# A change to a kernel

A Trainium2 kernel in Tile for eight cores. Each change is traced through the code before it is run; then its result is given, and at the end why.

## The inputs

From the reference program:

~~~python
kernel_name = 'mk_macaron_d1_jaxref_r4_709d52'
~~~

The reference program's inputs, by name, type and shape, before any split over the cores:

~~~text
L0_attn_hidden_states: bfloat16 [1, 2048, 512]
L0_attn_Wq: bfloat16 [512, 768]
L0_attn_Wk: bfloat16 [512, 768]
L0_attn_Wv: bfloat16 [512, 768]
L0_attn_Wa: bfloat16 [512, 6]
L0_attn_Wb: bfloat16 [512, 6]
L0_attn_Wg: bfloat16 [512, 768]
L0_attn_Wo: bfloat16 [768, 512]
L0_attn_conv_q: bfloat16 [768, 4]
L0_attn_conv_k: bfloat16 [768, 4]
L0_attn_conv_v: bfloat16 [768, 4]
L0_attn_rms_w: bfloat16 [128]
L0_ffn_gate_w: bfloat16 [8, 512]
L0_ffn_gate_b: bfloat16 [8]
L0_ffn_bias: bfloat16 [8]
L0_ffn_w1: bfloat16 [8, 352, 512]
L0_ffn_b1: bfloat16 [8, 352]
L0_ffn_w2: bfloat16 [8, 512, 352]
L0_ffn_b2: bfloat16 [8, 512]
~~~

## The kernel

This version passes the check below. Parts that the changes do not touch are left out, as marked.

~~~python
import math
from contextlib import ExitStack
import ml_dtypes
import numpy as np
import concourse.bass as bass
from concourse import mybir
from concourse.libnrt import PhysicalAddress
from concourse.replica_groups import get_dma_mask_from_physical, logical_to_physical_core_id
FP32 = mybir.dt.float32
BF16 = mybir.dt.bfloat16
U32 = mybir.dt.uint32
ACT = mybir.ActivationFunctionType
ALU = mybir.AluOpType
ENG = mybir.EngineType
NC = 8
T = 256
D = 512
E = 8
H = 352
EH = E * H
NJ = EH // 128
NB = NJ // 2
W1P = ((0, 2), (2, 6), (6, 11))
W2P = ((0, 6), (6, 11))
MAGIC = 12582912.0
EPS = 1e-5
MESH = ("core_a", "core_b", "hbm")
def input_shard_spec():
    return {
        "L0_attn_hidden_states": (None, MESH, None),
        "L0_ffn_w1": ("hbm", None, ("core_a", "core_b")),
        "L0_ffn_w2": ("hbm", ("core_a", "core_b"), None),
    }
def _consts():
    bf = ml_dtypes.bfloat16
    sel = np.zeros((128, 3, 2, 128), np.float32)
    for i in range(3):
        for h in range(2):
            cols = slice(64 * h, 64 * h + 64)
            sel[2 * i + h, i, 0, cols] = 1.0
            sel[32 + 2 * i + h, i, 0, cols] = 1.0
            sel[64 + 2 * i + h, i, 1, cols] = 1.0
    selE = np.zeros((8, 2, 128), np.float32)
    for e in range(E):
        selE[e, e // 4, 32 * (e % 4) : 32 * (e % 4) + 32] = 1.0
    cf = np.zeros((128, 144), np.float32)
    cf[:, 0:128] = np.eye(128)
    pp = np.arange(128) % 64
    inv = (1.0 / 10000.0 ** ((2.0 * pp).astype(np.float32) / np.float32(128))).astype(np.float32)
    cf[:, 128] = (inv.astype(np.float64) / (2 * math.pi)).astype(np.float32)
    cf[:, 129] = math.pi / 2
    cf[:, 130] = EPS
    cf[:, 131] = -0.5
    cf[:, 136:144] = np.arange(8)
    carry = np.zeros((NC, 128, 16), np.float32)
    halo = np.zeros((NC, 24, 3), np.float32)
# ... lines 57 to 66 left out
    idb[64:128, 257] = 1.0
    return idb.astype(bf), sel.astype(bf), selE.astype(bf), cf, carry, halo.astype(bf)
def kernel(tc, ins, outs):
    nc = tc.nc
# ... lines 71 to 80 left out
    with ExitStack() as es:
        cst = es.enter_context(tc.tile_pool(name="cst", bufs=1))
        wp = es.enter_context(tc.tile_pool(name="wp", bufs=1))
        act = es.enter_context(tc.tile_pool(name="act", bufs=1))
        wk = es.enter_context(tc.tile_pool(name="wk", bufs=2))
        ps = es.enter_context(tc.tile_pool(name="ps", bufs=4, space=bass.MemoryType.PSUM))
        pst = es.enter_context(tc.tile_pool(name="pst", bufs=2, space=bass.MemoryType.PSUM))
        psy = es.enter_context(tc.tile_pool(name="psy", bufs=1, space=bass.MemoryType.PSUM))
        wes = ExitStack()
        raww = wes.enter_context(tc.tile_pool(name="raww", bufs=1))
        w1T = [wp.tile([128, 8, b - a, 128], BF16, name=f"w1T{a}") for a, b in W1P]
        w2T = [wp.tile([128, 8, b - a, 128], BF16, name=f"w2T{a}") for a, b in W2P]
        hbuf = cst.tile([24, D], BF16, name="hbuf")
        cbuf = [cst.tile([128, 8, 3 * n], FP32, name=f"cbuf{n}") for n in (2, 1)]
        every = act.tile([128, 7, 2, D], BF16, name="every")
        cce = ExitStack()
        cc = cce.enter_context(
            tc.collective(replica_groups=[list(range(8))], shared_outs=[t[:] for t in w1T + w2T] + [hbuf[:], cbuf[0][:], cbuf[1][:]], sems=8)
        )
        s_w1, s_w2, s_halo, s_carry = cc.sems[0:3], cc.sems[3:5], cc.sems[5], cc.sems[6:8]
        es.enter_context(tc.manual_schedule(engines={ENG.PE, ENG.Pool, ENG.DVE, ENG.Activation}))
        x0 = act.tile([128, 2, D], BF16, name="x0")
        xv = x_d[0].rearrange("(t p) d -> p t d", p=128)
        w1o = raww.tile([128, NB, 128], BF16, name="w1o")
        w1v = g("ffn_w1")[:, :, :].rearrange("e h d -> (e h) d").rearrange("(p j) d -> p j d", j=NB)
        idt = cst.tile([128, 258], BF16, name="idt")
        ident = idt[:, 0:128]
        nident = idt[:, 128:256]
        blk2 = idt[:, 256:258]
        w2o = raww.tile([128, 4, H], BF16, name="w2o")
        gw_n = cst.tile([8, D], BF16, name="gw_n")
        gb = cst.tile([128, 2, 8], BF16, name="gb")
        b1n = cst.tile([128, 2, NB], BF16, name="b1n")
        b2 = cst.tile([128, D], BF16, name="b2")
        cf = cst.tile([128, 144], FP32, name="cf")
        selE = cst.tile([128, 2, 128], BF16, name="selE")
        cmz = cst.tile([128, 2, 128], BF16, name="cmz")
        wz = cst.tile([128, 512], BF16, name="wz")
# ... lines 119 to 127 left out
        nhalf = cst.tile([128, 1], FP32, name="nhalf")
        nc.gpsimd.memset(nhalf[:], -0.5)
        nc.gpsimd.memset(b2[:], 0.0)
        nc.sync.dma_start(out=gw_n[:], in_=g("ffn_gate_w")[:, :])
        nc.sync.dma_start(out=gb[:, 0], in_=g("ffn_gate_b")[:].rearrange("(o e) -> o e", o=1).to_broadcast([128, 8]))
# ... lines 133 to 137 left out
        wab = cst.tile([128, 2, 4, 6], BF16, name="wab")
        cw = cst.tile([128, 3, 3, 2, 4], BF16, name="cw")
        rw = cst.tile([128, 2], BF16, name="rw")
        hsel = cst.tile([24, 3], BF16, name="hsel")
        cmask = cst.tile([128, 16], FP32, name="cmask")
        sel = cst.tile([128, 3, 2, 128], BF16, name="sel")
# ... lines 144 to 149 left out
        for b in range(2):
            nc.sync.dma_start(out=rw[64 * b : 64 * b + 64], in_=g("attn_rms_w")[:].rearrange("(p e) -> p e", e=2))
        nc.sync.dma_start(out=sel[:], in_=sel_d[:, :, :, :])
        nc.sync.dma_start(out=idt[:, 128:258], in_=id_d[:, 128:258])
        pid = nc.sync.partition_id()
        nc.sync.dma_start(out=hsel[:], in_=halo_d[bass.ds(pid, 1), :, :].rearrange("o p k -> p (o k)"))
        nc.sync.dma_start(out=cmask[:], in_=carry_d[bass.ds(pid, 1), :, :].rearrange("o p k -> p (o k)"))
        dum = cst.tile([8, 4], BF16, name="dum")
        nc.scalar.activation(dum[:, 0:1], wz[0:8, 0:1], ACT.Silu)
        class LN:
            def __init__(self, xin):
                self.xin = xin
            def bn(self):
                self.st = wk.tile([128, 6], FP32, tag="st", name="st")
                nc.vector.bn_stats(self.st[:], self.xin)
            def rest(self):
                self.mv = wk.tile([128, 2], FP32, tag="mv", name="mv")
                nc.vector.bn_aggr(self.mv[:], self.st[:])
                ve = wk.tile([128, 1], FP32, tag="ve", name="ve")
                nc.vector.tensor_scalar_add(ve[:], self.mv[:, 1:2], EPS)
                self.rs = wk.tile([128, 1], FP32, tag="rs", name="rs")
                nc.gpsimd.tensor_tensor(out=self.rs[:], in0=ve[:], in1=nhalf[:], op=ALU.pow)
            def rest_act(self):
                self.mv = wk.tile([128, 2], FP32, tag="mv", name="mv")
                nc.vector.bn_aggr(self.mv[:], self.st[:])
                sd = wk.tile([128, 1], FP32, tag="sd", name="sd")
                nc.scalar.activation(sd[:], self.mv[:, 1:2], ACT.Sqrt, bias=cf[:, 130:131])
                self.rs = wk.tile([128, 1], FP32, tag="rs", name="rs")
                nc.vector.reciprocal(self.rs[:], sd[:])
            def stats(self):
                self.bn()
                self.rest()
            def negate(self):
                self.nm = wk.tile([128, 1], FP32, tag="nm", name="nm")
                nc.vector.tensor_scalar(out=self.nm[:], in0=self.mv[:, 0:1], scalar1=-1.0, scalar2=None, op0=ALU.mult)
            def apply_act(self, xn):
                nb = wk.tile([128, 1], FP32, tag="nb", name="nb")
                nc.gpsimd.tensor_mul(nb[:], self.nm[:], self.rs[:])
                nc.scalar.activation(xn, self.xin, ACT.Identity, scale=self.rs[:, 0:1], bias=nb[:, 0:1])
            def apply(self, xn):
                nc.vector.tensor_scalar(
                    out=xn, in0=self.xin, scalar1=self.mv[:, 0:1], scalar2=self.rs[:, 0:1], op0=ALU.subtract, op1=ALU.mult
                )
        def split_hl(y, hi, lo):
            nc.scalar.copy(hi, y)
            nc.vector.tensor_sub(lo, y, hi)
        def transpose_tile(xn, dst, eng=nc.vector.tensor_copy):
            p = pst.tile([128, 1024], BF16, tag="pt", name="pt")
            for k in range(4):
                nc.tensor.transpose(p[:, k * 128 : (k + 1) * 128], xn[:, k * 128 : (k + 1) * 128], ident)
            eng(dst, p[:, 0:512].rearrange("p (k t) -> p k t", k=4))
        w1s = [raww.tile([128, b - a, 128], BF16, name=f"w1s{a}") for a, b in W1P]
        w2s = [raww.tile([128, b - a, 128], BF16, name=f"w2s{a}") for a, b in W2P]
        w2of = w2o[:].rearrange("p e h -> p (e h)")
        def share(src, own, pieces, n, eng, dst, sem):
            lo, hi = pieces[n]
            p = pst.tile([128, 1024], BF16, tag="pt", name="pt")
            for j in range(lo, hi):
                nc.tensor.transpose(p[:, (j - lo) * 128 : (j - lo + 1) * 128], src(j), ident)
            eng(own[n][:], p[:, 0 : 128 * (hi - lo)].rearrange("p (j d) -> p j d", d=128))
            inc = cc.remote_dma_broadcast_einops(dst[n][:], own[n][:], remote_sem=sem[n], repeat="R p j f -> S p R j f")
            cc.wait_inc(sem[n], inc, acquire=[dst[n][:]])
        def share_w1(n, eng):
            share(lambda j: w1o[:, j], w1s, W1P, n, eng, w1T, s_w1)
        def share_w2(n, eng):
            share(lambda j: w2of[:, j::NB], w2s, W2P, n, eng, w2T, s_w2)
        def w1block(n, k):
            j, half = n // 2, n % 2
            for t, (a, b) in zip(w1T, W1P):
                if a <= j < b:
                    return t[:, 2 * k + half, j - a]
        def w2block(n, q):
            j, half = n // 2, n % 2
            for t, (a, b) in zip(w2T, W2P):
                if a <= j < b:
                    return t[:].rearrange("p (q h) j d -> p q h j d", h=2)[:, q, half, j - a]
        gwT = cst.tile([128, 4, 8], BF16, name="gwT")
        b1T = cst.tile([128, 2, NB], FP32, name="b1T")
        def prep_small():
            p_ = pst.tile([128, 1024], BF16, tag="pt", name="pt")
            for k in range(4):
                nc.tensor.transpose(p_[:, k * 8 : k * 8 + 8], gw_n[:, k * 128 : (k + 1) * 128], ident[0:8, 0:8])
            nc.vector.tensor_copy(out=gwT[:].rearrange("p k e -> p (k e)"), in_=p_[:, 0:32])
        class Gate:
            def scores(self, xnT):
                sc = ps.tile([128, 2, 8], FP32, tag="ps", name="sc")
                for t in range(2):
                    for k in range(4):
                        nc.tensor.matmul(
                            sc[:, t], lhsT=xnT[:, k, t * 128 : (t + 1) * 128], rhs=gwT[:, k], start=(k == 0), stop=(k == 3)
                        )
                self.sc = sc
            def pick(self):
                s = wk.tile([128, 2, 8], FP32, tag="s", name="s")
                nc.vector.tensor_add(s[:], self.sc[:], gsum[:].unsqueeze(1).to_broadcast([128, 2, 8]))
                m8 = wk.tile([128, 2, 8], FP32, tag="m8", name="m8")
                i8 = wk.tile([128, 2, 8], U32, tag="i8", name="i8")
                for t in range(2):
                    nc.vector.max(m8[:, t], s[:, t])
                dd = wk.tile([128, 2, 1], FP32, tag="dd", name="dd")
                nc.vector.tensor_sub(dd[:], m8[:, :, 0:1], m8[:, :, 1:2])
                self.th = wk.tile([128, 2, 1], FP32, tag="th", name="th")
# ... lines 252 to 255 left out
            def onehot(self):
                idf = wk.tile([128, 2, 2], FP32, tag="idf", name="idf")
                nc.vector.tensor_copy(out=idf[:], in_=self.i8[:, :, 0:2])
                self.eq = wk.tile([128, 2, 2, 8], FP32, tag="eq", name="eq")
# ... lines 260 to 265 left out
                self.gg = wk.tile([128, 2, 2], FP32, tag="gg", name="gg")
# ... lines 267 to 270 left out
            def weigh(self):
                em = wk.tile([128, 2, 2, 8], FP32, tag="em", name="em")
                nc.vector.tensor_mul(em[:], self.eq[:], self.gg[:].unsqueeze(3).to_broadcast([128, 2, 2, 8]))
                nc.vector.tensor_add(cmz[:, :, 0:8], em[:, :, 0], em[:, :, 1])
            def comb(self):
                self.combT = wk.tile([128, T], BF16, tag="combT", name="combT")
                p = ps.tile([128, 1024], BF16, tag="ps", name="pc")
                for t in range(2):
                    nc.tensor.transpose(p[:, t * 128 : (t + 1) * 128], cmz[:, t], ident)
                nc.vector.tensor_copy(out=self.combT[:], in_=p[:, 0:256])
                self.cbt = act.tile([128, 2, T], BF16, tag="cbt", name="cbt")
            def bcast(self):
                p = ps.tile([128, 2, T], FP32, tag="ps", name="pb")
                for u in range(2):
                    nc.tensor.matmul(p[:, u], lhsT=selE[:, u], rhs=self.combT[:], start=True, stop=True)
                nc.vector.tensor_copy(out=self.cbt[:], in_=p[:])
        def scale_h(h, cbt, j):
            nc.vector.tensor_mul(h[:, 2 * j : 2 * j + 2], h[:, 2 * j : 2 * j + 2], cbt[:])
        phs = {}
        def up_mm(j, xnT, s=slice(0, T)):
            if j not in phs:
                phs[j] = ps.tile([128, 2, T], FP32, tag="ps", name="ph")
            for u in range(2):
                for k in range(4):
                    nc.tensor.matmul(
                        phs[j][:, u, s], lhsT=w1block(2 * j + u, k), rhs=xnT[:, k, s], start=(k == 0), stop=(k == 3)
                    )
        def up_act(j, h):
            p = phs.pop(j)
            for u in range(2):
                nc.scalar.activation(h[:, 2 * j + u], p[:, u], ACT.Silu, bias=b1T[:, u, j : j + 1])
        def down(t, h, y, lo, hi):
            for n in range(lo, hi):
                nc.tensor.matmul(
                    y[:], lhsT=h[:, n, t * 128 : (t + 1) * 128], rhs=w2block(n, slice(0, 4)), start=False, stop=(n == NJ - 1)
                )
        def bias(t, combT, y, first):
            nc.tensor.matmul(y[:], lhsT=combT[:, t * 128 : (t + 1) * 128], rhs=b2[:], start=first, stop=False)
        def warm(n):
            p = pst.tile([128, 512], FP32, tag="pt", name="pwarm")
            for _ in range(n):
                nc.tensor.matmul(p[:], lhsT=wz[:, 0:128], rhs=wz[:], start=True, stop=True)
        def warm_in(n):
            p = ps.tile([128, 512], FP32, tag="ps", name="pwarm")
            for _ in range(n):
                nc.tensor.matmul(p[:], lhsT=wz[:, 0:128], rhs=wz[:], start=True, stop=True)
        def send(oc, n, t, c):
            for arm in tc.SwitchCoreId([ENG.Pool], n=256):
# ... lines 319 to 321 left out
                if rank == 0:
                    oc.wait_entry_barrier(synchronizes=[every[:, :, t, c]])
                    oc.wait_inc(oc.sems[n], sum(bin(m).count("1") for m in masks[1:]), acquire=[every[:, :, t, c]])
                    continue
                dst = PhysicalAddress.from_phys(peers[0], node_id=arm.node_id_4)
# ... lines 327 to 334 left out
        xnT = act.tile([128, 4, T], BF16, tag="xnT", name="xnT")
        xn = [wk.tile([128, D], BF16, tag="xn", name="xn") for t in range(2)]
        h = act.tile([128, NJ, T], BF16, tag="h", name="h")
# ... lines 338 to 348 left out
        yt = [psy.tile([128, D], FP32, tag=f"y{t}", name=f"y{t}") for t in range(2)]
# ... lines 350 to 364 left out
        gsum = cst.tile([128, 8], FP32, name="gsum")
        nc.vector.tensor_add(gsum[:], gb[:, 0], gb[:, 1])
        def ldw(nm):
            t = wp.tile([128, 4, 768], BF16, name=nm)
            nc.gpsimd.dma_start(out=t[:], in_=g("attn_" + nm)[:, :].rearrange("(k p) c -> p k c", p=128))
            return t
        wk_, wq, wv, wg = ldw("Wk"), ldw("Wq"), ldw("Wv"), ldw("Wg")
        wo = wp.tile([128, 3, 2, D], BF16, name="wo")
# ... lines 373 to 394 left out
        cwf = cst.tile([128, 12, 4], FP32, name="cwf")
# ... lines 396 to 399 left out
        diag = wp.tile([128, 12, 4, 128], BF16, name="diag")
# ... lines 401 to 409 left out
        wabx = cst.tile([128, 4, 128], BF16, name="wabx")
# ... lines 411 to 414 left out
        zer = cst.tile([64, T], BF16, name="zer")
        nc.gpsimd.memset(zer[:], 0.0)
        cmT = cst.tile([128, T], BF16, name="cmT")
        nc.gpsimd.memset(cmT[:], 0.0)
        ca = cst.tile([128, 6, 9], FP32, name="ca")
        cd = cst.tile([128, 6, 9], FP32, name="cd")
        nc.gpsimd.memset(ca[:], 0.0)
        nc.gpsimd.memset(cd[:], 0.0)
        rwf = cst.tile([128, 2], FP32, name="rwf")
        nc.gpsimd.tensor_copy(out=rwf[:], in_=rw[:])
        wes.close()
        att = es.enter_context(tc.tile_pool(name="att", bufs=1, reuse_waits="tile"))
        xT = att.tile([128, 4, T + 3], BF16, name="xT")
        xn2 = att.tile([128, 2, D], BF16, name="xn2")
        x1h = act.tile([128, 2, D], BF16, name="x1h")
        x1l = act.tile([128, 2, D], BF16, name="x1l")
        y0, y1 = yt
        bias(1, gt.combT, y1, False)
        bias(0, gt.combT, y0, False)
        down(1, h, y1, 0, NJ)
        ln = LN(y1[:])
        ln.stats()
        ln.negate()
        ln.apply_act(xn2[:, 1])
        inc = cc.remote_dma_broadcast_einops(
            hbuf[:], xn2[125:128, 1], remote_sem=s_halo, repeat="R p f -> S (R p) f"
        )
        cc.wait_inc(s_halo, inc, acquire=[hbuf[:]])
        down(0, h, y0, 0, 16)
        transpose_tile(xn2[:, 1], xT[:, :, 3 + 128 : 3 + 256])
        split_hl(y1[:], x1h[:, 1], x1l[:, 1])
        down(0, h, y0, 16, NJ)
        ln = LN(y0[:])
        ln.stats()
        raw = att.tile([128, 12, T + 3], BF16, name="raw")
        srcs = [c for i in range(3) for c in ((wk_, 256 * i), (wq, 256 * i), (wv, 256 * i), (wv, 256 * i + 1))]
        def proj(grp, lo, hi, eng):
            p = ps.tile([128, 512], FP32, tag="ps", name="pr")
            n = hi - lo
            pv = p[:, 0 : 3 * n].rearrange("p (c n) -> p c n", c=3)
            for u in range(3):
                w, off = srcs[3 * grp + u]
                end = 256 * (off // 256 + 1)
                for k in range(4):
                    nc.tensor.matmul(pv[:, u], lhsT=w[:, k, off:end:2], rhs=xT[:, k, lo:hi], start=(k == 0), stop=(k == 3))
            dst = raw[:, 3 * grp : 3 * grp + 3, lo:hi]
            if eng == "act":
                nc.scalar.copy(dst, pv)
            else:
                nc.vector.tensor_copy(out=dst, in_=pv)
        sg = att.tile([128, 3, 2, T], BF16, name="sg")
        def gate(i, t):
            s = slice(128 * t, 128 * t + 128)
            p = ps.tile([128, 2, 128], FP32, tag="ps", name="pg")
            for e in range(2):
                for k in range(4):
                    nc.tensor.matmul(
                        p[:, e],
                        lhsT=wg[:, k, 256 * i + e : 256 * (i + 1) : 2],
                        rhs=xT[:, k, 3 + 128 * t : 131 + 128 * t],
                        start=(k == 0),
                        stop=(k == 3),
                    )
            nc.scalar.activation(sg[:, i, :, s], p[:], ACT.Silu)
        split_hl(y0[:], x1h[:, 0], x1l[:, 0])
        proj(0, 131, 259, "act")
        proj(1, 131, 259, "act")
        ln.apply(xn2[:, 0])
        proj(2, 131, 259, "act")
        gate(0, 1)
        transpose_tile(xn2[:, 0], xT[:, :, 3:131])
        proj(3, 131, 259, "act")
        p = ps.tile([128, 4, 4], FP32, tag="ps", name="phl")
        for k in range(4):
            nc.tensor.matmul(p[:, k, 0:3], lhsT=hbuf[:, k * 128 : (k + 1) * 128], rhs=hsel[:], start=True, stop=True)
        nc.vector.tensor_copy(out=xT[:, :, 0:3], in_=p[:, :, 0:3])
        gate(1, 1)
        csb = att.tile([128, 3, 2, T], BF16, name="csb")
        pk = [att.tile([128, 3 * n], FP32, name=f"pk{n}") for n in (2, 1)]
        rs_ = {}
        hh = act.tile([128, NJ * T], BF16, tag="h", name="hh")
        mm = hh[:, 0 : 12 * T].rearrange("p (m i e t) -> p m i e t", m=2, i=3, e=2)
        loc = att.tile([128, 3, 2, T], FP32, name="loc")
        vv = att.tile([128, 3, 2, T], BF16, name="vv")
        def conv(c, p, start, stop):
            for k in range(4):
                nc.tensor.matmul(
                    p, lhsT=diag[:, c, k], rhs=raw[:, c, k : k + T], start=start and k == 0, stop=stop and k == 3
                )
        def angle(i):
            p = ps.tile([128, 512], FP32, tag="ps", name="pd")
            conv(4 * i, p[:, 0:T], True, False)
            conv(4 * i + 1, p[:, 0:T], False, True)
            u = wk.tile([128, T], FP32, tag="u", bufs=3, name="u")
            nc.scalar.activation(u[:], p[:, 0:T], ACT.Copy, scale=cf[:, 128:129])
            return u
        def reduce_angle(i, u):
            kk = wk.tile([128, T], FP32, tag="kk", name="kk")
            nc.vector.tensor_scalar_add(kk[:], u[:], MAGIC)
            r = wk.tile([128, T], FP32, tag="r", bufs=3, name="r")
            nc.vector.scalar_tensor_tensor(
                out=r[:], in0=kk[:], scalar=MAGIC, in1=u[:], op0=ALU.subtract, op1=ALU.subtract
            )
            rs_[i] = r
        def trig(i):
            r = rs_[i]
            ra = wk.tile([128, T], FP32, tag="ra", name="ra")
            nc.scalar.activation(ra[:], r[:], ACT.Abs)
            nc.scalar.activation(csb[:, i, 1], r[:], ACT.Sin, scale=-2 * math.pi)
            nc.scalar.activation(csb[:, i, 0], ra[:], ACT.Sin, scale=-2 * math.pi, bias=cf[:, 129:130])
        def vconv(i):
            p = ps.tile([128, 2, T], FP32, tag="ps", name="pv")
            for e in range(2):
                conv(4 * i + 2 + e, p[:, e], True, True)
            return p
        def mix(i):
            for m in range(2):
                nc.vector.tensor_mul(mm[:, m, i], vv[:, i], csb[:, i, m].unsqueeze(1).to_broadcast([128, 2, T]))
        def write(i):
            p = ps.tile([128, 2, T], FP32, tag="ps", name="pw")
            nc.tensor.matmul(p[:, 0], lhsT=ident, rhs=mm[:, 0, i, 0], start=True, stop=False)
            nc.tensor.matmul(p[:, 0], lhsT=nident, rhs=mm[:, 1, i, 1], start=False, stop=True)
            nc.tensor.matmul(p[:, 1], lhsT=ident, rhs=mm[:, 0, i, 1], start=True, stop=False)
            nc.tensor.matmul(p[:, 1], lhsT=ident, rhs=mm[:, 1, i, 0], start=False, stop=True)
            return p
        def scan(i, p, a, es_=(0, 1)):
            for e in es_:
                nc.vector.tensor_tensor_scan(loc[:, i, e], a[:, 0], p[:, e], initial=0.0, op0=ALU.mult, op1=ALU.add)
        def decay(i, tag):
            p = psy.tile([128, 2, T], FP32, tag=tag, name="pdc")
            nc.tensor.matmul(p[:, 0], lhsT=sel[:, i, 0], rhs=abT[:], start=True, stop=True)
            nc.tensor.matmul(p[:, 1], lhsT=sel[:, i, 1], rhs=abT[:], start=True, stop=True)
            be = wk.tile([128, T], BF16, tag="be", bufs=3, name="be")
            nc.scalar.copy(be[:], p[:, 1])
            a = wk.tile([128, 1, T], FP32, tag="alS", bufs=3, name="alS")
            nc.scalar.copy(a[:, 0], p[:, 0])
            return a, be
        def strength(i, p, be):
            nc.vector.tensor_mul(vv[:, i], p[:], be[:].unsqueeze(1).to_broadcast([128, 2, T]))
        for e in range(2):
            nc.gpsimd.tensor_scalar(out=wo[:, :, e], in0=wo[:, :, e], scalar1=rwf[:, e : e + 1], scalar2=None, op0=ALU.mult)
        proj(0, 0, 131, "act")
        pab = ps.tile([128, T], FP32, tag="ps", name="pab")
        for k in range(4):
            nc.tensor.matmul(pab[:], lhsT=wabx[:, k], rhs=xT[:, k, 3:], start=(k == 0), stop=(k == 3))
        th = att.tile([128, T], FP32, name="tha")
        nc.scalar.activation(th[:], pab[:], ACT.Tanh, scale=0.5)
        proj(1, 0, 131, "act")
        al32 = att.tile([128, T], FP32, name="al32")
        nc.vector.tensor_scalar(out=al32[:], in0=th[:], scalar1=0.5, scalar2=0.5, op0=ALU.mult, op1=ALU.add)
        abT = att.tile([128, T], BF16, name="abT")
        nc.vector.tensor_copy(out=abT[:], in_=al32[:])
        nc.vector.tensor_sub(abT[32:64], al32[32:64], abT[32:64])
        u0 = angle(0)
        proj(2, 0, 131, "act")
        d0, be0 = decay(0, "y1")
        reduce_angle(0, u0)
        cum32 = att.tile([64, T], FP32, name="cum32")
        nc.vector.tensor_tensor_scan(cum32[:], al32[0:64], zer[:], initial=1.0, op0=ALU.mult, op1=ALU.add)
        trig(0)
        nc.vector.tensor_copy(out=cmT[0:64], in_=cum32[:])
        nc.gpsimd.tensor_sub(cmT[32:64], cum32[32:64], cmT[32:64])
        v0 = vconv(0)
        u1 = angle(1)
        strength(0, v0, be0)
        mix(0)
        proj(3, 0, 131, "act")
        reduce_angle(1, u1)
        w0 = write(0)
        trig(1)
        d1, be1 = decay(1, "y0")
        scan(0, w0, d0)
        v1 = vconv(1)
        u2 = angle(2)
        strength(1, v1, be1)
        mix(1)
        d2, be2 = decay(2, "y1")
        v2 = vconv(2)
        pc3 = pst.tile([128, 512], FP32, tag="pt", name="pc3")
        for i in range(3):
            nc.tensor.matmul(pc3[:, i : i + 1], lhsT=sel[:, i, 0], rhs=cmT[:, T - 1 : T], start=True, stop=True)
        reduce_angle(2, u2)
        w1_ = write(1)
        trig(2)
        nc.scalar.copy(pk[0][:, 4:6], pc3[:, 0:2])
        nc.scalar.copy(pk[1][:, 2:3], pc3[:, 2:3])
        strength(2, v2, be2)
        scan(1, w1_, d1, (0,))
        mix(2)
        scan(1, w1_, d1, (1,))
        gate(2, 1)
        gate(0, 0)
        w2_ = write(2)
        locv = loc[:].rearrange("p i e t -> p (i e) t")
        def share_tail(g):
            lo, hi = ((0, 4), (4, 6))[g]
            nc.vector.tensor_copy(out=pk[g][:, 0 : hi - lo], in_=locv[:, lo:hi, T - 1])
            inc = cc.remote_dma_broadcast_einops(cbuf[g][:], pk[g][:], remote_sem=s_carry[g], repeat="R p f -> S p R f")
            cc.wait_inc(s_carry[g], inc, acquire=[cbuf[g][:]])
        share_tail(0)
        scan(2, w2_, d2)
        gate(1, 0)
        gate(2, 0)
        share_tail(1)
        pal = []
        def decays(lo, hi):
            pa = ps.tile([128, 2, T], FP32, tag="ps", name="pcm")
            for i in range(lo, hi):
                nc.tensor.matmul(pa[:, i - lo], lhsT=sel[:, i, 0], rhs=cmT[:], start=True, stop=True)
                pal.append(pa[:, i - lo])
        decays(0, 2)
        decays(2, 3)
        nc.scalar.activation(dum[:, 1:2], sg[0:8, 2, 1, 0:1], ACT.Sqrt, scale=0.0)
        yo = []
        for t in range(2):
            y = psy.tile([128, D], FP32, tag=f"y{t}", name=f"yo{t}")
            nc.tensor.matmul(y[:], lhsT=ident, rhs=x1h[:, t], start=True, stop=False)
            nc.tensor.matmul(y[:], lhsT=ident, rhs=x1l[:, t], start=False, stop=False)
            yo.append(y)
        warm(1)
        cr = att.tile([128, 6, 9], FP32, name="cr")
        def state(g):
            lo, hi = ((0, 4), (4, 6))[g]
            n = hi - lo
            nc.vector.tensor_mul(
                cd[:, lo:hi, 1:9],
                cbuf[g][:, :, 0:n].rearrange("p r c -> p c r"),
                cmask[:, 0:8].unsqueeze(1).to_broadcast([128, n, 8]),
            )
            nc.vector.tensor_tensor(
                out=ca[:, lo:hi, 1:9].rearrange("p (i e) r -> p i e r", e=2),
                in0=cbuf[g][:, :, n : n + n // 2].rearrange("p r c -> p c r").unsqueeze(2).to_broadcast([128, n // 2, 2, 8]),
                in1=cmask[:, 8:16].unsqueeze(1).unsqueeze(1).to_broadcast([128, n // 2, 2, 8]),
                op=ALU.max,
            )
            nc.vector.tensor_tensor_scan(
                cr[:, lo:hi].rearrange("p c r -> p (c r)"),
                ca[:, lo:hi].rearrange("p c r -> p (c r)"),
                cd[:, lo:hi].rearrange("p c r -> p (c r)"),
                initial=0.0,
                op0=ALU.mult,
                op1=ALU.add,
            )
        ot = att.tile([128, 3, 2, T], BF16, name="ot")
        sq = hh[:, 12 * T : 18 * T].rearrange("p (i e t) -> p i e t", i=3, e=2)
        og = att.tile([128, 3, 2, T], BF16, name="og")
        rbS = att.tile([128, 2, 128], BF16, name="rbS")
        def fix(i):
            for e in range(2):
                c = 2 * i + e
                nc.vector.scalar_tensor_tensor(
                    out=ot[:, i, e], in0=pal[i], scalar=cr[:, c, 8:9], in1=loc[:, i, e], op0=ALU.mult, op1=ALU.add
                )
        def norm(i, p):
            nc.scalar.activation(sq[:, i], ot[:, i], ACT.Square)
            for t in range(2):
                for e in range(2):
                    nc.tensor.matmul(
                        p[:, t], lhsT=sq[:, i, e, t * 128 : (t + 1) * 128], rhs=blk2, start=(e == 0), stop=(e == 1)
                    )
        def root(p, n):
            ms = wk.tile([128, n, 2, 2], FP32, tag=f"ms{n}", name="ms")
            nc.scalar.activation(ms[:], p, ACT.Sqrt, scale=1.0 / 128, bias=cf[:, 130:131])
            return ms
        def invert(ms, n):
            r = wk.tile([128, n, 2, 2], BF16, tag=f"r{n}", name="r")
            with nc.allow_low_precision(reason="bf16 operand of the output projection"):
                nc.vector.reciprocal(r[:], ms[:])
            rx = wk.tile([128, n, 2, 2, 64], BF16, tag=f"rx{n}", name="rx")
            nc.vector.tensor_copy(out=rx[:], in_=r[:].unsqueeze(4).to_broadcast([128, n, 2, 2, 64]))
            ptiles = []
            for t in range(2):
                if t * n % 2 == 0:
                    p = ps.tile([128, 512], FP32, tag="ps", name="prb")
                v = p[:, t * (2 - n) * 128 : (t * (2 - n) + n) * 128].rearrange("p (n t) -> p n t", n=n)
                for i in range(n):
                    nc.tensor.matmul(
                        v[:, i], lhsT=rx[:, i, t].rearrange("p h f -> p (h f)"), rhs=ident, start=True, stop=True
                    )
                ptiles.append(v)
            return ptiles
        def norm_mul(lo, hi, t, b):
            o = og[:, lo:hi, :, t * 128 : (t + 1) * 128]
            nc.vector.tensor_mul(o, o, b.unsqueeze(2).to_broadcast([128, hi - lo, 2, 128]))
        def oproj(i, t):
            for e in range(2):
                nc.tensor.matmul(
                    yo[t][:], lhsT=og[:, i, e, t * 128 : (t + 1) * 128], rhs=wo[:, i, e], start=False, stop=(i + e == 3)
                )
        x2 = act.tile([128, 2, D], FP32, name="x2")
        xnT = act.tile([128, 4, T], BF16, tag="xnT", name="xnT2")
        xn = [wk.tile([128, D], BF16, tag="xn", name="xn") for t in range(2)]
        state(0)
        fix(0)
        nc.gpsimd.tensor_mul(og[:, 0], ot[:, 0], sg[:, 0])
        q01 = pst.tile([128, 2, 2, 2], FP32, tag="pt", name="pss")
        norm(0, q01[:, 0])
        warm_in(1)
        fix(1)
        nc.gpsimd.tensor_mul(og[:, 1], ot[:, 1], sg[:, 1])
        norm(1, q01[:, 1])
        m01 = root(q01[:], 2)
        warm_in(4)
        state(1)
        cce.close()
        fix(2)
        q2 = pst.tile([128, 2, 2], FP32, tag="pt", name="pss2")
        rb01 = invert(m01, 2)
        norm(2, q2[:])
        warm_in(3)
        nc.vector.tensor_mul(og[:, 2], ot[:, 2], sg[:, 2])
        m2 = root(q2[:].unsqueeze(1), 1)
        nc.scalar.copy(rbS[:], rb01[1])
        norm_mul(0, 2, 0, rb01[0])
        rb2 = invert(m2, 1)
        oproj(0, 0)
        oproj(1, 0)
        norm_mul(0, 2, 1, rbS[:])
        for t in range(2):
            norm_mul(2, 3, t, rb2[t])
        oproj(2, 0)
        for i in range(3):
            oproj(i, 1)
        lns = [LN(yo[t][:]) for t in range(2)]
        lns[0].bn()
        lns[0].rest_act()
        lns[0].apply(xn[0][:])
        lns[1].bn()
        warm(4)
        x3 = act.tile([128, 2, D], BF16, name="x3")
        h = act.tile([128, NJ, T], BF16, tag="h", name="h2")
        transpose_tile(xn[0], xnT[:, :, 0:128])
        lns[1].rest_act()
        nc.scalar.activation(dum[:, 2:3], lns[1].mv[0:8, 0:1], ACT.Silu)
        lns[1].apply(xn[1][:])
        NF = 4
        for j in range(NF):
# ... lines 752 to 764 left out
        for j in range(NF, NB):
            up_mm(j, xnT)
            up_act(j, h)
            if j < NF + 2:
                nc.scalar.copy(x2[:, j - NF], yo[j - NF][:])
            if j == 5:
                gt.comb()
# ... lines 772 to 784 left out
        def finish_part(n, t, c, y):
            nc.vector.tensor_add(x3[:, t, c], y[:, c], x2[:, t, c])
            send(oc, n, t, c)
            nc.scalar.dma_start(out=ov[t][:, 0, c], in_=x3[:, t, c])
            nc.sync.dma_start(out=ov[t][:, 1:8, c], in_=every[:, :, t, c])
        y0 = psy.tile([128, D], FP32, tag="y0", name="y0")
# ... lines 791 to 793 left out
        y1 = psy.tile([128, D], FP32, tag="y1", name="y1")
        y1b = ps.tile([128, D], FP32, tag="ps", name="y1b")
# ... lines 796 to 809 left out
~~~

## The check

Each version is built for the chip and then run in the instruction-level simulator with its race detector on. The run must end, and the outputs must be finite and agree with the reference within bounds. A version can fail by a data race, a semaphore race, a deadlock, NaN or inf, wrong values, a read of memory that it has not written, or a refusal by the build. The simulator fills memory that was never written with NaN and refuses most reads of bytes that still belong to an earlier tile. Tile gives a tile its slot at its first write; tiles of one tag take their slots in the order in which the code first writes them, while other ready work may be reordered; a deadlock over slots is found when the kernel is built. The race detector takes semaphore waits and drains, with what follows from them, as order. Queue order serves between TensorE's matmuls and transposes, except in the row-tile case below; on another engine it does not order a compute instruction's write after an earlier compute instruction's read, whatever the distance. It also counts as data races, when nothing orders them, two engines on one PSUM bank and 32-partition quadrant, reads included; two matmuls from different row tiles of one tiling mode into one bank and quadrant; and two Pool instructions in which different Q7 cores both read or both write the same 16 partitions, the cores being counted from each operand's start partition. A wait on an engine's compute instruction covers its earlier compute instructions. Most reads of SBUF or PSUM bytes last written under another tensor's name are refused, padding included.

## Change 1, to the kernel above

~~~diff
--- before.py
+++ after.py
@@ -50,7 +50,7 @@
     cf[:, 128] = (inv.astype(np.float64) / (2 * math.pi)).astype(np.float32)
     cf[:, 129] = math.pi / 2
     cf[:, 130] = EPS
-    cf[:, 131] = -0.5
+    cf[:, 132] = 1.0 / cf[:, 128]
     cf[:, 136:144] = np.arange(8)
     carry = np.zeros((NC, 128, 16), np.float32)
     halo = np.zeros((NC, 24, 3), np.float32)
@@ -91,13 +91,13 @@
         w1T = [wp.tile([128, 8, b - a, 128], BF16, name=f"w1T{a}") for a, b in W1P]
         w2T = [wp.tile([128, 8, b - a, 128], BF16, name=f"w2T{a}") for a, b in W2P]
         hbuf = cst.tile([24, D], BF16, name="hbuf")
-        cbuf = [cst.tile([128, 8, 3 * n], FP32, name=f"cbuf{n}") for n in (2, 1)]
+        cbuf = [cst.tile([128, 8, 3], FP32, name=f"cbuf{n}") for n in range(3)]
         every = act.tile([128, 7, 2, D], BF16, name="every")
         cce = ExitStack()
         cc = cce.enter_context(
-            tc.collective(replica_groups=[list(range(8))], shared_outs=[t[:] for t in w1T + w2T] + [hbuf[:], cbuf[0][:], cbuf[1][:]], sems=8)
+            tc.collective(replica_groups=[list(range(8))], shared_outs=[t[:] for t in w1T + w2T] + [hbuf[:]] + [t[:] for t in cbuf], sems=9)
         )
-        s_w1, s_w2, s_halo, s_carry = cc.sems[0:3], cc.sems[3:5], cc.sems[5], cc.sems[6:8]
+        s_w1, s_w2, s_halo, s_carry = cc.sems[0:3], cc.sems[3:5], cc.sems[5], cc.sems[6:9]
         es.enter_context(tc.manual_schedule(engines={ENG.PE, ENG.Pool, ENG.DVE, ENG.Activation}))
         x0 = act.tile([128, 2, D], BF16, name="x0")
         xv = x_d[0].rearrange("(t p) d -> p t d", p=128)
@@ -169,13 +169,6 @@
                 nc.vector.tensor_scalar_add(ve[:], self.mv[:, 1:2], EPS)
                 self.rs = wk.tile([128, 1], FP32, tag="rs", name="rs")
                 nc.gpsimd.tensor_tensor(out=self.rs[:], in0=ve[:], in1=nhalf[:], op=ALU.pow)
-            def rest_act(self):
-                self.mv = wk.tile([128, 2], FP32, tag="mv", name="mv")
-                nc.vector.bn_aggr(self.mv[:], self.st[:])
-                sd = wk.tile([128, 1], FP32, tag="sd", name="sd")
-                nc.scalar.activation(sd[:], self.mv[:, 1:2], ACT.Sqrt, bias=cf[:, 130:131])
-                self.rs = wk.tile([128, 1], FP32, tag="rs", name="rs")
-                nc.vector.reciprocal(self.rs[:], sd[:])
             def stats(self):
                 self.bn()
                 self.rest()
@@ -448,7 +441,7 @@
         ln.stats()
         raw = att.tile([128, 12, T + 3], BF16, name="raw")
         srcs = [c for i in range(3) for c in ((wk_, 256 * i), (wq, 256 * i), (wv, 256 * i), (wv, 256 * i + 1))]
-        def proj(grp, lo, hi, eng):
+        def proj(grp, lo, hi):
             p = ps.tile([128, 512], FP32, tag="ps", name="pr")
             n = hi - lo
             pv = p[:, 0 : 3 * n].rearrange("p (c n) -> p c n", c=3)
@@ -457,11 +450,7 @@
                 end = 256 * (off // 256 + 1)
                 for k in range(4):
                     nc.tensor.matmul(pv[:, u], lhsT=w[:, k, off:end:2], rhs=xT[:, k, lo:hi], start=(k == 0), stop=(k == 3))
-            dst = raw[:, 3 * grp : 3 * grp + 3, lo:hi]
-            if eng == "act":
-                nc.scalar.copy(dst, pv)
-            else:
-                nc.vector.tensor_copy(out=dst, in_=pv)
+            nc.scalar.activation(raw[:, 3 * grp : 3 * grp + 3, lo:hi], pv, ACT.Copy, scale=cf[:, 128:129])
         sg = att.tile([128, 3, 2, T], BF16, name="sg")
         def gate(i, t):
             s = slice(128 * t, 128 * t + 128)
@@ -477,20 +466,19 @@
                     )
             nc.scalar.activation(sg[:, i, :, s], p[:], ACT.Silu)
         split_hl(y0[:], x1h[:, 0], x1l[:, 0])
-        proj(0, 131, 259, "act")
-        proj(1, 131, 259, "act")
+        proj(0, 131, 259)
+        proj(1, 131, 259)
         ln.apply(xn2[:, 0])
-        proj(2, 131, 259, "act")
+        proj(2, 131, 259)
         gate(0, 1)
-        transpose_tile(xn2[:, 0], xT[:, :, 3:131])
-        proj(3, 131, 259, "act")
         p = ps.tile([128, 4, 4], FP32, tag="ps", name="phl")
         for k in range(4):
             nc.tensor.matmul(p[:, k, 0:3], lhsT=hbuf[:, k * 128 : (k + 1) * 128], rhs=hsel[:], start=True, stop=True)
         nc.vector.tensor_copy(out=xT[:, :, 0:3], in_=p[:, :, 0:3])
-        gate(1, 1)
+        transpose_tile(xn2[:, 0], xT[:, :, 3:131])
+        proj(3, 131, 259)
         csb = att.tile([128, 3, 2, T], BF16, name="csb")
-        pk = [att.tile([128, 3 * n], FP32, name=f"pk{n}") for n in (2, 1)]
+        pk = [att.tile([128, 3], FP32, name=f"pk{n}") for n in range(3)]
         rs_ = {}
         hh = act.tile([128, NJ * T], BF16, tag="h", name="hh")
         mm = hh[:, 0 : 12 * T].rearrange("p (m i e t) -> p m i e t", m=2, i=3, e=2)
@@ -505,15 +493,14 @@
             p = ps.tile([128, 512], FP32, tag="ps", name="pd")
             conv(4 * i, p[:, 0:T], True, False)
             conv(4 * i + 1, p[:, 0:T], False, True)
-            u = wk.tile([128, T], FP32, tag="u", bufs=3, name="u")
-            nc.scalar.activation(u[:], p[:, 0:T], ACT.Copy, scale=cf[:, 128:129])
-            return u
+            kk = wk.tile([128, T], FP32, tag="kk", bufs=3, name="kk")
+            nc.scalar.activation(kk[:], p[:, 0:T], ACT.Copy, bias=MAGIC)
+            return p, kk
         def reduce_angle(i, u):
-            kk = wk.tile([128, T], FP32, tag="kk", name="kk")
-            nc.vector.tensor_scalar_add(kk[:], u[:], MAGIC)
+            p, kk = u
             r = wk.tile([128, T], FP32, tag="r", bufs=3, name="r")
             nc.vector.scalar_tensor_tensor(
-                out=r[:], in0=kk[:], scalar=MAGIC, in1=u[:], op0=ALU.subtract, op1=ALU.subtract
+                out=r[:], in0=kk[:], scalar=MAGIC, in1=p[:, 0:T], op0=ALU.subtract, op1=ALU.subtract
             )
             rs_[i] = r
         def trig(i):
@@ -545,7 +532,7 @@
             nc.tensor.matmul(p[:, 0], lhsT=sel[:, i, 0], rhs=abT[:], start=True, stop=True)
             nc.tensor.matmul(p[:, 1], lhsT=sel[:, i, 1], rhs=abT[:], start=True, stop=True)
             be = wk.tile([128, T], BF16, tag="be", bufs=3, name="be")
-            nc.scalar.copy(be[:], p[:, 1])
+            nc.scalar.activation(be[:], p[:, 1], ACT.Copy, scale=cf[:, 132:133])
             a = wk.tile([128, 1, T], FP32, tag="alS", bufs=3, name="alS")
             nc.scalar.copy(a[:, 0], p[:, 0])
             return a, be
@@ -553,20 +540,20 @@
             nc.vector.tensor_mul(vv[:, i], p[:], be[:].unsqueeze(1).to_broadcast([128, 2, T]))
         for e in range(2):
             nc.gpsimd.tensor_scalar(out=wo[:, :, e], in0=wo[:, :, e], scalar1=rwf[:, e : e + 1], scalar2=None, op0=ALU.mult)
-        proj(0, 0, 131, "act")
+        proj(0, 0, 131)
         pab = ps.tile([128, T], FP32, tag="ps", name="pab")
         for k in range(4):
             nc.tensor.matmul(pab[:], lhsT=wabx[:, k], rhs=xT[:, k, 3:], start=(k == 0), stop=(k == 3))
         th = att.tile([128, T], FP32, name="tha")
         nc.scalar.activation(th[:], pab[:], ACT.Tanh, scale=0.5)
-        proj(1, 0, 131, "act")
+        proj(1, 0, 131)
         al32 = att.tile([128, T], FP32, name="al32")
         nc.vector.tensor_scalar(out=al32[:], in0=th[:], scalar1=0.5, scalar2=0.5, op0=ALU.mult, op1=ALU.add)
         abT = att.tile([128, T], BF16, name="abT")
         nc.vector.tensor_copy(out=abT[:], in_=al32[:])
         nc.vector.tensor_sub(abT[32:64], al32[32:64], abT[32:64])
         u0 = angle(0)
-        proj(2, 0, 131, "act")
+        proj(2, 0, 131)
         d0, be0 = decay(0, "y1")
         reduce_angle(0, u0)
         cum32 = att.tile([64, T], FP32, name="cum32")
@@ -578,64 +565,19 @@
         u1 = angle(1)
         strength(0, v0, be0)
         mix(0)
-        proj(3, 0, 131, "act")
+        proj(3, 0, 131)
         reduce_angle(1, u1)
         w0 = write(0)
         trig(1)
-        d1, be1 = decay(1, "y0")
-        scan(0, w0, d0)
-        v1 = vconv(1)
-        u2 = angle(2)
-        strength(1, v1, be1)
-        mix(1)
-        d2, be2 = decay(2, "y1")
-        v2 = vconv(2)
-        pc3 = pst.tile([128, 512], FP32, tag="pt", name="pc3")
-        for i in range(3):
-            nc.tensor.matmul(pc3[:, i : i + 1], lhsT=sel[:, i, 0], rhs=cmT[:, T - 1 : T], start=True, stop=True)
-        reduce_angle(2, u2)
-        w1_ = write(1)
-        trig(2)
-        nc.scalar.copy(pk[0][:, 4:6], pc3[:, 0:2])
-        nc.scalar.copy(pk[1][:, 2:3], pc3[:, 2:3])
-        strength(2, v2, be2)
-        scan(1, w1_, d1, (0,))
-        mix(2)
-        scan(1, w1_, d1, (1,))
-        gate(2, 1)
-        gate(0, 0)
-        w2_ = write(2)
         locv = loc[:].rearrange("p i e t -> p (i e) t")
         def share_tail(g):
-            lo, hi = ((0, 4), (4, 6))[g]
-            nc.vector.tensor_copy(out=pk[g][:, 0 : hi - lo], in_=locv[:, lo:hi, T - 1])
+            nc.vector.tensor_copy(out=pk[g][:, 0:2], in_=locv[:, 2 * g : 2 * g + 2, T - 1])
             inc = cc.remote_dma_broadcast_einops(cbuf[g][:], pk[g][:], remote_sem=s_carry[g], repeat="R p f -> S p R f")
             cc.wait_inc(s_carry[g], inc, acquire=[cbuf[g][:]])
-        share_tail(0)
-        scan(2, w2_, d2)
-        gate(1, 0)
-        gate(2, 0)
-        share_tail(1)
-        pal = []
-        def decays(lo, hi):
-            pa = ps.tile([128, 2, T], FP32, tag="ps", name="pcm")
-            for i in range(lo, hi):
-                nc.tensor.matmul(pa[:, i - lo], lhsT=sel[:, i, 0], rhs=cmT[:], start=True, stop=True)
-                pal.append(pa[:, i - lo])
-        decays(0, 2)
-        decays(2, 3)
-        nc.scalar.activation(dum[:, 1:2], sg[0:8, 2, 1, 0:1], ACT.Sqrt, scale=0.0)
-        yo = []
-        for t in range(2):
-            y = psy.tile([128, D], FP32, tag=f"y{t}", name=f"yo{t}")
-            nc.tensor.matmul(y[:], lhsT=ident, rhs=x1h[:, t], start=True, stop=False)
-            nc.tensor.matmul(y[:], lhsT=ident, rhs=x1l[:, t], start=False, stop=False)
-            yo.append(y)
-        warm(1)
+        pal = {}
         cr = att.tile([128, 6, 9], FP32, name="cr")
         def state(g):
-            lo, hi = ((0, 4), (4, 6))[g]
-            n = hi - lo
+            lo, hi, n = 2 * g, 2 * g + 2, 2
             nc.vector.tensor_mul(
                 cd[:, lo:hi, 1:9],
                 cbuf[g][:, :, 0:n].rearrange("p r c -> p c r"),
@@ -701,33 +643,78 @@
                 nc.tensor.matmul(
                     yo[t][:], lhsT=og[:, i, e, t * 128 : (t + 1) * 128], rhs=wo[:, i, e], start=False, stop=(i + e == 3)
                 )
+        d1, be1 = decay(1, "y0")
+        pc3 = pst.tile([128, 512], FP32, tag="pt", name="pc3")
+        for i in range(3):
+            nc.tensor.matmul(pc3[:, i : i + 1], lhsT=sel[:, i, 0], rhs=cmT[:, T - 1 : T], start=True, stop=True)
+        for i in range(3):
+            nc.scalar.copy(pk[i][:, 2:3], pc3[:, i : i + 1])
+        scan(0, w0, d0)
+        share_tail(0)
+        v1 = vconv(1)
+        u2 = angle(2)
+        strength(1, v1, be1)
+        mix(1)
+        d2, be2 = decay(2, "y1")
+        pa = psy.tile([128, T], FP32, tag="y0", name="pc0")
+        nc.tensor.matmul(pa[:], lhsT=sel[:, 0, 0], rhs=cmT[:], start=True, stop=True)
+        pal[0] = pa[:]
+        v2 = vconv(2)
+        reduce_angle(2, u2)
+        state(0)
+        fix(0)
+        w1_ = write(1)
+        trig(2)
+        scan(1, w1_, d1, (0,))
+        strength(2, v2, be2)
+        mix(2)
+        scan(1, w1_, d1, (1,))
+        gate(0, 0)
+        nc.gpsimd.tensor_mul(og[:, 0], ot[:, 0], sg[:, 0])
+        gate(1, 1)
+        w2_ = write(2)
+        share_tail(1)
+        q01 = pst.tile([128, 2, 2, 2], FP32, tag="pt", name="pss")
+        norm(0, q01[:, 0])
+        scan(2, w2_, d2)
+        gate(1, 0)
+        gate(2, 1)
+        gate(2, 0)
+        share_tail(2)
+        nc.scalar.activation(dum[:, 1:2], sg[0:8, 2, 1, 0:1], ACT.Sqrt, scale=0.0)
+        pa = ps.tile([128, 2, T], FP32, tag="ps", name="pcm")
+        for i in (1, 2):
+            nc.tensor.matmul(pa[:, i - 1], lhsT=sel[:, i, 0], rhs=cmT[:], start=True, stop=True)
+            pal[i] = pa[:, i - 1]
+        yo = []
+        for t in range(2):
+            y = psy.tile([128, D], FP32, tag=f"y{t}", name=f"yo{t}")
+            nc.tensor.matmul(y[:], lhsT=ident, rhs=x1h[:, t], start=True, stop=False)
+            nc.tensor.matmul(y[:], lhsT=ident, rhs=x1l[:, t], start=False, stop=False)
+            yo.append(y)
+        warm_in(1)
         x2 = act.tile([128, 2, D], FP32, name="x2")
         xnT = act.tile([128, 4, T], BF16, tag="xnT", name="xnT2")
         xn = [wk.tile([128, D], BF16, tag="xn", name="xn") for t in range(2)]
-        state(0)
-        fix(0)
-        nc.gpsimd.tensor_mul(og[:, 0], ot[:, 0], sg[:, 0])
-        q01 = pst.tile([128, 2, 2, 2], FP32, tag="pt", name="pss")
-        norm(0, q01[:, 0])
-        warm_in(1)
+        state(1)
         fix(1)
         nc.gpsimd.tensor_mul(og[:, 1], ot[:, 1], sg[:, 1])
         norm(1, q01[:, 1])
         m01 = root(q01[:], 2)
-        warm_in(4)
-        state(1)
+        warm_in(3)
+        state(2)
         cce.close()
         fix(2)
         q2 = pst.tile([128, 2, 2], FP32, tag="pt", name="pss2")
+        norm(2, q2[:])
         rb01 = invert(m01, 2)
-        norm(2, q2[:])
         warm_in(3)
         nc.vector.tensor_mul(og[:, 2], ot[:, 2], sg[:, 2])
         m2 = root(q2[:].unsqueeze(1), 1)
         nc.scalar.copy(rbS[:], rb01[1])
         norm_mul(0, 2, 0, rb01[0])
+        oproj(0, 0)
         rb2 = invert(m2, 1)
-        oproj(0, 0)
         oproj(1, 0)
         norm_mul(0, 2, 1, rbS[:])
         for t in range(2):
@@ -737,15 +724,14 @@
             oproj(i, 1)
         lns = [LN(yo[t][:]) for t in range(2)]
         lns[0].bn()
-        lns[0].rest_act()
+        lns[0].rest()
         lns[0].apply(xn[0][:])
         lns[1].bn()
         warm(4)
         x3 = act.tile([128, 2, D], BF16, name="x3")
         h = act.tile([128, NJ, T], BF16, tag="h", name="h2")
         transpose_tile(xn[0], xnT[:, :, 0:128])
-        lns[1].rest_act()
-        nc.scalar.activation(dum[:, 2:3], lns[1].mv[0:8, 0:1], ACT.Silu)
+        lns[1].rest()
         lns[1].apply(xn[1][:])
         NF = 4
         for j in range(NF):
~~~

### Trace

1. The hunks in order:
   - cf column 131 (-0.5) is dropped and column 132 becomes `1.0 / cf[:, 128]`.
   - `cbuf` becomes three tiles [128,8,3]; `sems` goes from 8 to 9; `s_carry` is `cc.sems[6:9]`.
   - `rest_act` is removed.
   - `proj` loses `eng` and writes `raw` with scale `cf[:, 128:129]`.
   - The `phl` block moves before the second `transpose_tile`, and `gate(1, 1)` moves later.
   - `pk` becomes three tiles [128,3].
   - `angle` returns its PSUM tile and `kk`; tag "u" goes and "kk" gets 3 bufs.
   - `decay` scales `be` by column 132.
   - Tail sharing and `state` go per group i, `pal` becomes a dict, and `pc0` takes psy tag "y0".
   - Norm, gates, warm-ups and `oproj(0, 0)` are reordered.
   - The last LNs use `rest`; the Silu on `dum` column 2 goes.

2. Scaling. Does moving the frequency factor before the conv change values? `raw` now holds f[p]·x with f = cf[p,128]. `conv` multiplies by `diag[:, c, k]`. How `diag` is filled is left out; its name, its 128×128 block per channel and tap, and the per-partition `cw` indicate a diagonal, so partition p stays p. Then the angle conv gives f times the sum of its two convs, which the old `scale=cf[:, 128:129]` produced afterwards. The value convs come out as f·v, and `strength` multiplies by `be` = beta/f. The product is v·beta as before. The halo columns 0:3 pass through `proj(..., 0, 131)` with the same factor, so both ranges of `raw` agree.

3. Range. f runs from 1/(2π)=0.159 at pp=0 to about 1.155e-4/6.283=1.84e-5 at pp=63, so 1/f is at most about 5.4e4. bf16 has fp32's exponent range, so relative rounding is unchanged and nothing becomes inf. Column 128 is never zero. Part of `_consts` is left out; the printed lines write no other value into column 132, and the printed code reads 131 nowhere.

4. `angle`: `nc.scalar.activation(kk[:], p[:, 0:T], ACT.Copy, bias=MAGIC)`. The Trainium skill's ScalarE page states that ACTIVATE computes func(scale·in+bias) with one rounding and allows an immediate bias, so kk = round(p)+MAGIC in fp32. `reduce_angle` gives (kk-MAGIC)-p, the same form as before, in [-0.5,0.5], with Sin at scale -2π. The new in1 is PSUM and in0 SBUF: one PSUM tensor input, which is legal for VectorE. Could ScalarE and VectorE read that bank together? The DVE instruction needs `kk`, written by the very ACT instruction that reads the bank, so it starts after that completes.

5. Slots of tag "ps" (4), in first-write order: proj0, pab, proj1, pd0, proj2, v0, pd1, proj3, w0, v1, pd2, v2, w1, gate00, gate11, w2, gate10, gate21, gate20, pcm, warm. With manual order, does each tile's fourth predecessor have its last reader earlier in the code?
   - proj3 follows pd0: `reduce_angle(0)` is earlier.
   - v1 follows v0: `strength(0)` is earlier.
   - pd2 follows pd1: `reduce_angle(1)` is earlier.
   - w1 follows w0: `scan(0)` is earlier.
   - gate00 follows v1: `strength(1)`. gate11 follows pd2: `reduce_angle(2)`. w2 follows v2: `strength(2)`. gate10 follows w1: the second half of `scan(1)`. pcm follows w2: `scan(2)`. All are earlier.
   - Then warm, warm, prb0, prb1: prb1 is the fourth after pcm, whose last reader, `fix(2)`, is earlier. The next warm and prb2 follow the two warm-ups. In `invert` with n=1, t=1 reuses the t=0 tile.

   No circular wait arises here.

6. Tag "pt" (2): pc3 is read by the three ACT copies at once; then q01, then q2. q01 stays live until `root(q01[:], 2)`, and only q2 comes between, taking pc3's slot. The mid-section `warm(1)`, which would have used this tag, became `warm_in(1)`. Does `norm(1)` starting in q01's bank spoil `norm(0)`'s values? A starting matmul clears bits, not data, and group 0 is complete, so its columns keep their sums.

7. psy "y0": `decay(1)`, both of whose copies precede `pc0`; `pc0` is read by `fix(0)` only; `yo0` is written after `fix(0)`. "y1": decay 0, decay 2, yo1, each after the previous copies. `pal[0]` is therefore not overwritten while needed. pcm holds `pal[1]`, `pal[2]` in one 2 KiB bank, both matmuls coming before `fix(1)`.

8. Sharing. For g=0,1,2: DVE writes `pk[g][:, 0:2]` from locv rows 2g:2g+2, ACT writes column 2 from pc3 column g; all three columns are written before the broadcast. cmT is written before pc3. Row 2g+e is loc[:, g, e], written by scan(g) just before each `share_tail(g)`; for g=1 both halves of `scan(1)` are earlier. Each group has its own semaphore 6, 7 or 8, and s_halo is 5, so no two broadcasts count into one. Every core sends group g before waiting on it, and nothing preceding that send needs a later group from a peer: no cycle over cores. The skill gives 256 semaphores per core; nine is one more than before.

9. `state(g)`: n=2, slices lo=2g, hi=2g+2. `cbuf[g][:, :, 0:2]` becomes [128,2,8] and matches `cd[:, lo:hi, 1:9]`. `cbuf[g][:, :, 2:3]` becomes [128,1,8], then [128,1,2,8], matching ca's [128,1,2,8]. Column 0 of both stays zero, resetting the 18-element scan per row. The reads follow the `acquire` on the same tile. `cce.close()` comes after `state(2)`, the last use.

10. Moved reads. `og[:, 0]` needs gates (0,1) and (0,0): both earlier. `og[:, 1]` needs (1,1) and (1,0): earlier. `og[:, 2]` needs (2,1) and (2,0): earlier. The `dum` Sqrt reads sg[0:8,2,1,0], written by gate(2,0). `gate(0, 0)` reads xT 3:131, written by the transpose. `phl` reads hbuf after the halo acquire and writes xT 0:3, before `proj(0, 0, 131)`. sq lies at 12T:18T of hh, apart from mm in 0:12T, so the early `norm(0)` does not touch mm of groups 1 and 2. The nested functions refer to `yo` only when called, after it is built.

11. End. `rest` writes mv, ve, rs in order; Pool's pow reads ve and nhalf in SBUF, so PSUM is not touched by Pool. `apply` reads mv and rs, both written. The later ACT copies from yo share a bank with DVE reads of the same tile, a pair that Tile serialises. `oproj(0, 0)` follows `norm_mul(0, 2, 0, ...)`. SBUF shrinks: u's 3 KiB goes and kk grows by 1 KiB.

12. Weighing. No slot cycle, unwritten read or unordered pair was found. The riskiest new access is `reduce_angle`'s PSUM read while the tile occupies a "ps" slot; it is closed by its dependence on `kk` and by `reduce_angle(1, u1)` standing before the second-next claimants. What remains is the builder's handling of an immediate bias on Copy and the left-out `diag` lines. The forecast is a pass.

Verdict before the run: it passes the check (chance of passing: 84 in 100).

### Result

The version passed the check.

## Why change 1 passed

A near version read memory that it had not written, or went out of bounds:

~~~text
concourse.bass_interp.WorkerFailure: Worker process crashed during simulation: 1 (exit code 1), 5 (exit code 1), 6 (exit code 1), 7 (exit code 1)
Worker 1 raised RuntimeError: Attempt to read data for sbuf tensor sg_593 (id: 95) accessed memory that's potentially conflicting with
- w2s6_189 (line 195, id: 40)
(The other workers' errors are in this exception's `raised`, and on stderr.)
~~~

From that version to this one:

~~~diff
--- before.py
+++ after.py
@@ -666,5 +666,4 @@
         w1_ = write(1)
         trig(2)
-        nc.gpsimd.tensor_mul(og[:, 0], ot[:, 0], sg[:, 0])
         scan(1, w1_, d1, (0,))
         strength(2, v2, be2)
@@ -672,4 +671,5 @@
         scan(1, w1_, d1, (1,))
         gate(0, 0)
+        nc.gpsimd.tensor_mul(og[:, 0], ot[:, 0], sg[:, 0])
         gate(1, 1)
         w2_ = write(2)
~~~

The place most easily broken is the early gating of group 0. `nc.gpsimd.tensor_mul(og[:, 0], ot[:, 0], sg[:, 0])` reads both token halves of `sg[:, 0]`. `gate(0, 1)` fills the second half early, next to the projections; the first half comes only from `gate(0, 0)`, through `nc.scalar.activation(sg[:, i, :, s], p[:], ACT.Silu)` with t=0. In this version the multiply stands directly after `gate(0, 0)`, so its read depends on that write.

The near version had the multiply after `trig(2)`, before `gate(0, 0)`. The `att` pool is opened after `wes.close()`, so `sg` lies on bytes freed by `raww`. Half of `sg[:, 0]` still belonged to an earlier tile, and the message names both sides: a read of `sg_593` conflicting with `w2s6_189`, the `raww` tile `w2s6`. The instruction is not named, but the moved multiply is the only differing line. A dependency that Tile adds here can only follow a write already issued in the code, so none covered the missing half.

The rule is the check's: most reads of bytes still belonging to an earlier tile are refused, this one among them. The other groups hold likewise: `gate(1, 1)` and `gate(1, 0)` precede the `og[:, 1]` multiply, and `gate(2, 1)` and `gate(2, 0)` the `og[:, 2]` one.

On a chip. No chip run of this version is shown, and a pass in the simulator leaves that open.

The trace in hindsight. Step 10 decided it: "`og[:, 0]` needs gates (0,1) and (0,0): both earlier" is the line on which the near version failed.

Step 5's list is incomplete at its head, since `gate(0, 1)`, `phl` and the earlier projections also take "ps" slots before proj0 of the second range; the order given from there on is right. Its pairs hold on a recount: four back from pcm, past gate20, gate21 and gate10, is w2, and `scan(2)` stands before pcm.

Step 6's "only q2 comes between" is false: q2 is first written by `norm(2, q2[:])`, which stands after `root(q01[:], 2)`, so no "pt" tile comes between. q2 does take pc3's slot.

Step 8's "just before each `share_tail(g)`" is exact only for g=0: gates stand between the scan and the send for g=1 and g=2. The scan is earlier in all three, which is what the step needs.

Step 12's "second-next claimants" is loose: the tile that step 5 sets against pd1 is pd2, the fourth "ps" tile after it, and `reduce_angle(1, u1)` stands before that.

Step 2 rested on the left-out filling of `diag`; the pass settles that doubt and the immediate bias on Copy, for the simulator only.

To carry over. When an elementwise read of a whole tile is moved earlier between calls that each fill part of it, list the calls that write each part and check that all stand before the read, above all when the tile reuses a closed pool's bytes.
